# A change to a kernel

A Trainium2 kernel in raw Bass. Each change is traced through the code before it is run; then its result is given, and at the end why.

## The inputs

From the reference program:

~~~python
kernel_name = 'mk_recurrent_d1_jaxref_r4_9cc255'
~~~

The reference program's inputs, by name, type and shape:

~~~text
L0_attn_u: float32 [8, 1024, 256]
L0_attn_D: float32 [256]
L0_attn_Lambda_re: float32 [64]
L0_attn_Lambda_im: float32 [64]
L0_attn_log_dt: float32 [256]
L0_attn_W_re: float32 [256, 64]
L0_attn_W_im: float32 [256, 64]
L0_ffn_w_gate: float32 [704, 256]
L0_ffn_w_up: float32 [704, 256]
L0_ffn_w_down: float32 [256, 704]
~~~

## The kernel

This version passes the check below. Parts that the changes do not touch are left out, as marked.

~~~python
from contextlib import ExitStack
import numpy as np
import concourse.bass as bass
from concourse import mybir
F32 = mybir.dt.float32
F16 = mybir.dt.float16
BF16 = mybir.dt.bfloat16
U32 = mybir.dt.uint32
ALU = mybir.AluOpType
ACT = mybir.ActivationFunctionType
AX_X = mybir.AxisListType.X
RMAX = bass.bass_isa.ReduceOp.max
P = 128
SEQS, LSEQ, H = 8, 1024, 256
NT = SEQS * LSEQ // P
NP = NT // 2
BPS = LSEQ // P
TAPS = 128
NS = 64
I = 704
BLK = 16
NB = I // BLK
XB = H // BLK
KT = H // P
RT = (I + P - 1) // P
NC11 = 2 * I // P
G8 = 8
EPS = 1e-5
TINY = 1e-12
SHRINK = 1.0 + 2.0 ** -22
XS = 2.0 ** 11
CS = 2.0 ** 8
MAGIC = 1.5 * 2.0 ** 23
SQ = 0.15625 * 2.0 ** 22
C0 = 1.375 * 2.0 ** 22
EXPONENT = 0x7F800000
class Steps:
    def __init__(self, eng, sem):
        self.eng, self.sem, self.n = eng, sem, 0
    def mark(self, ins):
        ins.then_inc(self.sem, 1)
        self.n = self.n + 1
        return ins
    def settle(self, upto=None):
        self.eng.wait_ge(self.sem, self.n if upto is None else upto)
def after(eng, sem, value):
    if not isinstance(value, int) or value > 0:
        eng.wait_ge(sem, value)
def build(nc, u, u_rev, D, Lre, Lim, logdt, Wre, Wim, wg, wu, wd, out):
    kpad = nc.dram_tensor("kpad", (H, 2, 3 * P), F16)
    u_t = u.rearrange("s l h -> (s l) h").rearrange("(t p) h -> p t h", p=P)
    urev = u_rev.rearrange("t p h -> p t h")
    out_t = out.rearrange("s l h -> (s l) h").rearrange("(t p) h -> p t h", p=P)
    with ExitStack() as ctx:
        ctx.enter_context(nc.allow_non_contiguous_dma(reason="a small load of D"))
        def sb(name, shape, dt):
            return ctx.enter_context(nc.sbuf_tensor(name, shape, dt))
        def sem(name):
            return ctx.enter_context(nc.semaphore(name))
        xh = sb("xh", [P, H, 2, NT], F16)
        gbuf = sb("gbuf", [P, NT, H], F32)
        wgu = sb("wgu", [P, 2, KT, 2 * I], F16)
        wdh = sb("wdh", [P, NC11, H], F16)
        wdl = sb("wdl", [P, RT, H], F16)
        id16 = sb("id16", [P, P], F16)
# ... lines 66 to 71 left out
        def carve(words):
            used[0] += words
            assert used[0] <= 14336
            return work[:, used[0] - words:used[0]]
        hbuf = [carve(2 * I) for _ in range(2)]
        rbuf = carve(I)
        hilo = [carve(2 * I).bitcast(F16).rearrange("p (t c) -> p t c", t=2) for _ in range(2)]
        sg = carve(I)
        hT = [carve(I).bitcast(F16).rearrange("p (c t) -> p c t", c=NC11) for _ in range(2)]
        tpl_words = [carve(4 * 2 * P) for _ in range(2)]
        tpl = [words.bitcast(F16).rearrange("p (r c) -> p r c", c=2 * P) for words in tpl_words]
        LOOP_ONLY = used[0]
# ... lines 84 to 92 left out
        d_bf, r_f16 = rbuf.bitcast(BF16), rbuf.bitcast(F16)
        xd_bf, xr_f16 = xr.bitcast(BF16), xr.bitcast(F16)
        su = [0]
        def small(words):
            su[0] += words
            assert su[0] <= 800
            return sm[:, su[0] - words:su[0]]
        HB, XH = slice(0, 2 * NB), slice(2 * NB, 2 * NB + 2 * XB)
        bm, s_, rs, fl = (small(2 * NB + 2 * XB) for _ in range(4))
        shi, slo = small(NB + XB).bitcast(BF16), small(NB + XB).bitcast(F16)
        mt, p2, ti = small(2), small(2), small(2)
        gsc = [small(2) for _ in range(2)]
        rs_c, nm_c = small(NT), small(NT)
        fin = [carved.rearrange("p (t h) -> p t h", t=4) for carved in (tpl_words[0], tpl_words[1], xin_words, xhl_words)]
        ps = ctx.enter_context(nc.psum_tensor("ps", [P, 4096], F32))
        p_gu = ps[:, 0:2 * I]
        p_hT = ps[:, 1536:1536 + I].bitcast(F16).rearrange("p (c t) -> p c t", c=NC11)
        p_dn = ps[:, 2560:3072].rearrange("p (t h) -> p t h", t=2)
        p_cv = ps[:, 3072:3584].rearrange("p (c t) -> p c t", c=G8)
        p_xT = ps[:, 3584:4096].bitcast(F16).rearrange("p (t c k) -> p t c k", t=2, c=4)
        yv = xh[:, :, :, :].rearrange("p h a t -> p (h a t)").bitcast(F32).rearrange(
            "p (g t c) -> p g t c", g=H // G8, c=G8)
        s_small = sem("s_small")
        s_wn = sem("s_wn")
        s_d = sem("s_d")
        s_w = sem("s_w")
        s_xa = [sem(f"s_xa{i}") for i in range(4)]
        s_const = sem("s_const")
        dve_n = sem("dve_n")
        act_n = sem("act_n")
# ... lines 123 to 189 left out
        hl_v = sem("hl_v")
        hT_p = sem("hT_p")
        hT_a = sem("hT_a")
        dn_p = sem("dn_p")
        g_a = sem("g_a")
# ... lines 195 to 197 left out
        f_l = sem("f_l")
        f_out = [sem(f"f_out{i}") for i in range(4)]
        RW = RT * H
        WW = 2 * RW + 2 * I
        scr = [0]
        def scratch(words):
            scr[0] += words
            assert scr[0] <= LOOP_ONLY - 2 * H
            return work[:, scr[0] - words:scr[0]]
# ... lines 207 to 240 left out
        W_MATS = ((0, nbk), (nbk, 2 * nbk), (2 * nbk, WW // BLK))
# ... lines 242 to 249 left out
        def scaled(m):
            a, b = W_MATS[m]
            return wbk[:, a:b], wbm[:, a:b].rearrange("p (b o) -> p b o", o=1).to_broadcast([P, b - a, BLK])
        C_GATE, C_FLOOR, C_DOWN, C_CONV, C_ROUND = range(5)
# ... lines 254 to 264 left out
        NF = NT // 4
        S_CONV, S_OUT = NP // 4, NP // 4 * 3
        PEEL = 4
        FIRST = (NP - 2 - S_OUT) * 2 + 2
        @block.sync
        def _(sp):
            def load_x(p, par):
                after(sp, x_n, p - 1)
                sp.dma_start(xin[par], u_t[:, bass.ds(p * 2, 2), :]).then_inc(x_in[par], 16)
            sp.dma_start(dt, bass.AP(logdt.tensor, logdt.offset, [[0, P], [1, H]])).then_inc(s_small, 16)
            for m, w in enumerate((Lre, Lim)):
                dst = (lre, lim)[m]
                for half in range(2):
                    sp.dma_start(dst[64 * half:64 * half + 64, :], w.rearrange("(n o) -> n o", o=1)).then_inc(s_small, 16)
            for m, w in enumerate((Wre, Wim)):
                for half in range(2):
# ... lines 281 to 284 left out
            for m, w in enumerate((wg, wu)):
                base = wraw[:, m * RW:(m + 1) * RW].rearrange("p (t k) -> p t k", k=H)
                sp.dma_start(base[:, 0:RT - 1, :], w[0:(RT - 1) * P, :].rearrange("(t p) k -> p t k", p=P)).then_inc(s_w, 16)
                sp.dma_start(base[0:I - (RT - 1) * P, RT - 1, :], w[(RT - 1) * P:I, :]).then_inc(s_w, 16)
            sp.dma_start(wraw[:, 2 * RW:].rearrange("p (t i) -> p t i", t=2),
                         wd.rearrange("(t p) i -> p t i", p=P)).then_inc(s_w, 16)
            for i in range(4):
                sp.dma_start(gbuf[:, 16 * i:16 * i + 16, :], urev[:, 16 * i:16 * i + 16, :]).then_inc(s_xa[i], 16)
            for p in range(2):
                load_x(p, p)
            load_x(2, 0)
            sp.wait_ge(k_zero, 1)
            for lo in (0, 2 * P - 1):
                w = P - 1 if lo == 0 else P
                sp.dma_start(kpad.ap()[:, :, lo:lo + w].rearrange("(p a) b i -> p (a b) i", p=P),
                             zero.bitcast(F16).rearrange("p (r i) -> p r i", i=P)[:, :, 0:w]).then_inc(k_pad, 16)
            def store_filter():
                sp.wait_ge(k_split, 2)
                for part, src in enumerate((kh, kl)):
                    for a in range(8):
                        sp.dma_start(
                            bass.AP(kpad, part * 3 * P + P - 1 + 16 * a, [[6 * P, 16], [16 * 6 * P, 16], [1, 16]]),
                            src[a::8, :].rearrange("p (g b) -> p g b", b=16)).then_inc(k_dram, 16)
            def load_t(n, par):
                after(sp, cv_h, n - 1)
                sp.dma_start(tpl[par], bass.AP(kpad, n * (4 * 6 * P), [[1, P], [3 * P, 8], [1, 2 * P]])
                             ).then_inc(t_in[par], 16)
            def final_in(n, par):
                sp.dma_start(fin[par], u_t[:, bass.ds(n * 4, 4), :]).then_inc(f_in[par], 16)
            def final_out(n, par):
                sp.wait_ge(f_m, n + 1)
                sp.dma_start(out_t[:, bass.ds(n * 4, 4), :], fin[par]).then_inc(f_out[par], 16)
            def finals(n):
                for par in range(2):
                    final_out(n + par, par)
                for par in range(2):
                    sp.wait_ge(f_out[par], n * 8 + 16)
                    final_in(n + 2 + par, par)
            for it in range(PEEL):
# ... lines 324 to 346 left out
            for n in range(2):
                final_in(n, n)
            for it in range(S_OUT, NP - 1):
                if it + 3 < NP:
                    load_x(it + 3, (it + 3) % 2)
                n = 2 * (it - S_OUT)
                if it < NP - 2:
                    finals(n)
                else:
                    sp.wait_ge(x_n, NP)
                    final_in(FIRST, 2)
                    sp.wait_ge(x_tp, NP)
                    final_in(FIRST + 1, 3)
                    for par in range(2):
                        final_out(n + par, par)
            for par in range(2):
                sp.wait_ge(f_l, par + 1)
                sp.dma_start(out_t[:, 4 * (FIRST + par):4 * (FIRST + par + 1), :], fin[2 + par]).then_inc(f_out[2 + par], 16)
            for par in range(2):
                sp.wait_ge(f_out[par], 16 * (FIRST // 2))
                sp.wait_ge(f_out[2 + par], 16)
        @block.gpsimd
        def _(pool):
            own = Steps(pool, pool_n)
            nc.gpsimd.memset(dk, 0.0).then_inc(s_const, 1)
            for t in (id16[:], id32):
                own.mark(nc.gpsimd.memset(t, 0.0))
                own.settle()
                own.mark(nc.gpsimd.affine_select(out=t, in_=t, compare_op=ALU.not_equal, fill=1.0, base=0,
                                                 pattern=[[-1, P]], channel_multiplier=1))
            own.mark(nc.gpsimd.memset(flip, 0.0))
            own.settle()
            own.mark(nc.gpsimd.affine_select(out=flip, in_=flip, compare_op=ALU.not_equal, fill=1.0, base=1 - P,
# ... lines 380 to 389 left out
            pool.wait_ge(k_zero, 1)
            def h_inverse(p, par):
                pool.wait_ge(rs_ok, p + 4)
                hb = hbuf[par][:, I:2 * I].rearrange("p (j b) -> p j b", j=BLK)
                nc.gpsimd.tensor_tensor(hb, hb, rs[:, NB:2 * NB].rearrange("p (o b) -> p o b", o=1).to_broadcast([P, BLK, NB]),
                                        ALU.mult).then_inc(v_p, 1)
            def x_inverse(p):
                pool.wait_ge(rs_ok, p + 1)
                v = xn.rearrange("p (t j b) -> p t j b", t=2, j=BLK)
                sc = rs[:, XH].rearrange("p (t o b) -> p t o b", t=2, o=1).to_broadcast([P, 2, BLK, XB])
                nc.gpsimd.tensor_tensor(v, v, sc, ALU.mult).then_inc(x_v, 1)
            def x_round(p):
                pool.wait_ge(x_e, p - 1)
                nc.gpsimd.tensor_tensor(xn, xe, xn, ALU.subtract).then_inc(x_ra, 1)
                pool.wait_ge(x_ra, p - 1)
                nc.gpsimd.tensor_tensor(xr_f16, xe, xn, ALU.subtract).then_inc(x_r, 1)
            def x_parts(p, par):
                pool.wait_ge(x_r, p + 1)
                pool.wait_ge(lo_ok, p + 1)
                after(pool, x_tp, p - 1)
                r = xr_f16.rearrange("p (t j b) -> p t j b", t=2, j=BLK)
                for part, sc in enumerate((shi, slo)):
                    o = xhl[par][:, :, part * H:(part + 1) * H].rearrange("p t (j b) -> p t j b", j=BLK)
                    nc.gpsimd.tensor_tensor(
                        o, r, sc[:, XH].rearrange("p (t o b) -> p t o b", t=2, o=1).to_broadcast([P, 2, BLK, XB]),
                        ALU.mult).then_inc(x_hl, 1)
            def a_low(g):
                pool.wait_ge(a_hi, g + 1)
                nc.gpsimd.tensor_tensor(xh[:, :, 1, bass.ds(g * 4, 4)].rearrange("p h t -> p t h"),
                                        gbuf[:, bass.ds(g * 4, 4), :],
                                        xh[:, :, 0, bass.ds(g * 4, 4)].rearrange("p h t -> p t h"), ALU.subtract
                                        ).then_inc(a_lo, 1)
            def final(n, par):
                pool.wait_ge(g_a, n * 4 + 4)
                g4 = gbuf[:, bass.ds(n * 4, 4), :]
                gc = g4.rearrange("p t (g c) -> p t g c", c=G8)
                nc.gpsimd.tensor_tensor(gc, gc, yv[:, :, bass.ds(n * 4, 4), :].rearrange("p g t c -> p t g c"),
                                        ALU.mult).then_inc(f_p, 1)
                pool.wait_ge(f_p, n + 1)
                pool.wait_ge(f_in[par], (n - par) * 8 + 16)
                nc.gpsimd.tensor_tensor(fin[par], fin[par], g4, ALU.add).then_inc(f_m, 1)
            def step(it, par, x, ch, a2=False, out=False):
                if ch and not out:
                    h_inverse(it - 1, 1 - par)
                if x:
                    x_inverse(it + 2)
                if out:
                    final(2 * (it - S_OUT), 0)
                if a2:
                    x_round(it + 2)
                if x:
                    x_parts(it + 2, par)
                if a2:
                    a_low(it * 2)
                if out:
                    final(2 * (it - S_OUT) + 1, 1)
# ... lines 446 to 461 left out
            pool.wait_ge(k_af, 1)
            nc.gpsimd.memset(sd_lo[:, :, I:RT * P], 0.0).then_inc(w_pad, 1)
            pool.wait_ge(w_sc, 1)
            pool.wait_ge(w_rp, 2)
            q, sc = scaled(2)
            nc.gpsimd.tensor_tensor(q, q, sc, ALU.mult).then_inc(w_d, 1)
            x_inverse(0)
            x_parts(0, 0)
            x_inverse(1)
            x_parts(1, 1)
            for it in range(PEEL):
                step(it, it % 2, True, it >= 1, a2=True)
                if it == 0:
                    pool.wait_ge(k_max, 1)
                    nc.gpsimd.partition_all_reduce(mxo[:, 3:4], mxi[:, 3:4], P, RMAX).then_inc(k_all, 1)
            with pool.Fori(0, (S_CONV - PEEL) // 2) as q:
                for par in range(2):
                    step(q * 2 + (PEEL + par), par, True, True, a2=True)
            with pool.Fori(0, (S_OUT - S_CONV) // 2) as q:
                for par in range(2):
                    step(q * 2 + (S_CONV + par), par, True, True)
            pool.wait_ge(cv_e, H // G8)
            for it in range(S_OUT, NP + 1):
                step(it, it % 2, it < NP - 2, it >= NP - 1, out=it < NP - 1)
        @block.scalar
        def _(act):
            def a_scale(g):
                for t in range(4):
                    tile = gbuf[:, bass.ds(g * 4 + t, 1), :].rearrange("p o h -> p (o h)")
                    ins = nc.scalar.activation(tile, tile, ACT.Identity, scale=rs_c[:, bass.ds(g * 4 + t, 1)],
                                               bias=nm_c[:, bass.ds(g * 4 + t, 1)])
                ins.then_inc(a_xs, 1)
            def a_high(g, count):
                act.wait_ge(a_xs, count)
                nc.scalar.activation(xh[:, :, 0, bass.ds(g * 4, 4)].rearrange("p h t -> p t h"),
                                     gbuf[:, bass.ds(g * 4, 4), :], ACT.Copy).then_inc(a_hi, 1)
            def x_norm(p, par):
                act.wait_ge(x_in[par], (p - par) * 8 + 16)
                after(act, x_r, p)
                for t in range(2):
                    ins = nc.scalar.activation(
                        xn[:, t * H:(t + 1) * H].rearrange("p (j b) -> p b j", j=BLK),
                        xin[par][:, t, :].rearrange("p (b j) -> p b j", j=BLK), ACT.Identity,
                        scale=rstd[:, bass.ds(p * 2 + t, 1)], bias=nmr[:, bass.ds(p * 2 + t, 1)])
                ins.then_inc(x_n, 1)
            def x_square(p, plus=False):
                act.wait_ge(x_v, p + 1)
                after(act, x_hl, p * 2)
                nc.scalar.activation(xd_bf, xn, ACT.Square, scale=float(SQ ** 0.5)).then_inc(x_sq, 1)
                if plus:
                    act.wait_ge(x_sq, p + 1)
                    nc.scalar.activation(xe, xd_bf, ACT.Identity, bias=con[:, C_ROUND:C_ROUND + 1]).then_inc(x_e, 1)
            def x_copy(p, par):
                act.wait_ge(x_tp, p + 1)
                after(act, gu_p, p * 2 - 2)
                nc.scalar.copy(xT[par], p_xT).then_inc(x_tc, 1)
            def h_copy(n, par):
                act.wait_ge(hT_p, n + 1)
                after(act, dn_p, n - 1)
                nc.scalar.copy(hT[par], p_hT).then_inc(hT_a, 1)
            def silu_gate(m):
                act.wait_ge(gu_p, m + 1)
                after(act, h_v, m)
                nc.scalar.activation(sg, p_gu[:, 0:I], ACT.Silu, scale=con[:, C_GATE:C_GATE + 1]).then_inc(sg_a, 1)
            def silu_out(n, t, par):
                act.wait_ge(dn_p, n + 1)
                nc.scalar.activation(gbuf[:, bass.ds(n, 1), :].rearrange("p o h -> p (o h)"), p_dn[:, t, :], ACT.Silu,
                                     scale=gsc[par][:, t:t + 1]).then_inc(g_a, 1)
            def square(p, par):
                after(act, hl_v, p)
                for t, done in enumerate((v_v, v_p)):
                    act.wait_ge(done, p + 1)
                    nc.scalar.activation(d_bf[:, t * I:t * I + I], hbuf[par][:, t * I:t * I + I], ACT.Square,
                                         scale=float(SQ ** 0.5)).then_inc(sq_a, 1)
            def y_copy(c8):
                act.wait_ge(cv_h, c8 * 2 + 2)
                nc.scalar.activation(yv[:, bass.ds(c8, 1), :, :].rearrange("p o t c -> p (o t) c"),
                                     p_cv.rearrange("p c t -> p t c"), ACT.Copy,
                                     scale=con[:, C_CONV:C_CONV + 1]).then_inc(cv_e, 1)
            def step(it, par, xs, xt, gu, ch, td, a2=False, cv=False):
                if td:
                    h_copy(it * 2 - 4, 0)
                if a2:
                    a_scale(it * 2)
                if gu:
                    silu_gate(it * 2)
                if ch:
                    square(it - 1, 1 - par)
                if td:
                    if a2:
                        act.wait_ge(a_lo, it - 1)
                        act.wait_ge(a_lv, it - 1)
                    silu_out(it * 2 - 4, 0, par)
                if xs > 0:
                    x_square(it + 2, a2)
                if a2:
                    a_high(it * 2, it + (NT // 8 + 1))
                    a_high(it * 2 + 1, it + (NT // 8 + 1))
                if cv:
                    y_copy(it * 2 - 2 * S_CONV)
                if td:
                    h_copy(it * 2 - 3, 1)
                if gu:
                    silu_gate(it * 2 + 1)
                if xt:
                    x_copy(it + 1, 1 - par)
                if xs > 1:
                    x_norm(it + 3, 1 - par)
                if td:
                    silu_out(it * 2 - 3, 1, par)
                if cv:
                    y_copy(it * 2 - 2 * S_CONV + 1)
            act.wait_ge(s_small, 16 * 5)
            nc.scalar.activation(dt, dt, ACT.Exp).then_inc(k_exp, 1)
            nc.scalar.activation(lre, lre, ACT.Exp).then_inc(k_exp, 1)
# ... lines 577 to 603 left out
            for m in range(2):
                act.wait_ge(w_g, m + 1)
                nc.scalar.copy(gu_hi[m], gu_src[m]).then_inc(w_h, 1)
            act.wait_ge(w_d, 1)
            for k in range(2):
                nc.scalar.copy(dn_hi[k], dn_src).then_inc(w_h, 1)
            def weights_out(n0, n1):
                for n in range(n0, n1, 2):
                    act.wait_ge(w_tr, n + 1)
                    src, dst = w_out[n]
                    nc.scalar.copy(dst, src).then_inc(w_ca, 1)
            act.wait_ge(k_pad, 32)
            x_norm(1, 1)
# ... lines 617 to 630 left out
            act.wait_ge(con_ok, 1)
            with act.Fori(0, (S_OUT - S_CONV) // 2) as q:
                for par in range(2):
                    step(q * 2 + (S_CONV + par), par, 2, True, True, True, True, cv=True)
            with act.Fori(0, (NP - 4 - S_OUT) // 2) as q:
                for par in range(2):
                    step(q * 2 + (S_OUT + par), par, 2, True, True, True, True)
            step(NP - 4, 0, 2, True, True, True, True)
            step(NP - 3, 1, 1, True, True, True, True)
            step(NP - 2, 0, 0, True, True, True, True)
            step(NP - 1, 1, 0, False, True, True, True)
            step(NP, 0, 0, False, False, True, True)
            step(NP + 1, 1, 0, False, False, False, True)
        @block.vector
        def _(dve):
            own = Steps(dve, dve_n)
            V = nc.vector
            def a_low(g):
                dve.wait_ge(a_hi, g + 1)
                V.tensor_tensor(xh[:, :, 1, bass.ds(g * 4, 4)].rearrange("p h t -> p t h"),
                                gbuf[:, bass.ds(g * 4, 4), :],
                                xh[:, :, 0, bass.ds(g * 4, 4)].rearrange("p h t -> p t h"), ALU.subtract
                                ).then_inc(a_lv, 1)
            def scales(p, par, x, ch):
                cols = slice(0 if ch else 2 * NB, 2 * NB + 2 * XB if x else 2 * NB)
                if x:
                    dve.wait_ge(x_n, p + 4)
                    own.mark(V.tensor_reduce(bm[:, XH].rearrange("p (t b) -> p t b", t=2),
                                             xn.rearrange("p (t j b) -> p t b j", t=2, j=BLK),
                                             AX_X, ALU.max, apply_absolute_value=True))
                if ch:
                    dve.wait_ge(h_v, p * 2 + 2)
                    own.mark(V.tensor_reduce(bm[:, HB].rearrange("p (t b) -> p t b", t=2),
                                             hbuf[par].rearrange("p (t j b) -> p t b j", t=2, j=BLK),
                                             AX_X, ALU.max, apply_absolute_value=True))
                after(dve, x_hl, p * 2 + 6 if x else 2 * NP)
                own.settle()
                own.mark(V.scalar_tensor_tensor(rs[:, cols], bm[:, cols], SHRINK / 6.0, fl[:, cols], ALU.mult, ALU.max))
                rs_done = own.n
                own.mark(V.scalar_tensor_tensor(s_[:, cols], bm[:, cols], 1.0 / 6.0, fl[:, cols], ALU.mult, ALU.max))
                own.settle(rs_done)
                V.reciprocal(rs[:, cols], rs[:, cols]).then_inc(rs_ok, 1)
                return cols
            def h_inverse(p, par, both):
                own.settle()
                own.mark(V.tensor_reduce(mt, s_[:, HB].rearrange("p (t b) -> p t b", t=2), AX_X, ALU.max))
                dve.wait_ge(rs_ok, p + 4)
                hb = hbuf[par].rearrange("p (t j b) -> p t j b", t=2, j=BLK)
                for t, done in enumerate((v_v, v_p)[0:2 if both else 1]):
                    V.tensor_tensor(hb[:, t], hb[:, t], rs[:, NB * t:NB * t + NB].rearrange("p (o b) -> p o b", o=1)
                                    .to_broadcast([P, BLK, NB]), ALU.mult).then_inc(done, 1)
                own.settle()
                own.mark(V.tensor_scalar(p2.bitcast(U32), mt.bitcast(U32), EXPONENT, None, ALU.bitwise_and))
            def h_powers(p, par):
                own.settle()
                own.mark(V.reciprocal(ti, p2))
                after(dve, g_a, p * 2 - 2)
                own.mark(V.tensor_scalar(gsc[par], p2, con[:, C_DOWN:C_DOWN + 1], None, ALU.mult))
            def h_normalise(seen):
                own.settle(seen)
                sh = s_[:, HB].rearrange("p (t b) -> p t b", t=2)
                own.mark(V.tensor_tensor(sh, sh, ti.rearrange("p (t o) -> p t o", o=1).to_broadcast([P, 2, NB]), ALU.mult))
            def scale_hi(cols, seen):
                own.settle(seen)
                own.mark(V.tensor_scalar(shi[:, cols], s_[:, cols], XS, None, ALU.mult))
            def scale_lo(cols, seen):
                own.settle(seen)
                V.scalar_tensor_tensor(slo[:, cols], s_[:, cols], XS, shi[:, cols], ALU.mult, ALU.subtract).then_inc(lo_ok, 1)
            def x_round_a(p):
                dve.wait_ge(x_sq, p + 1)
                own.mark(V.scalar_tensor_tensor(xn, xd_bf, C0, xn, ALU.add, ALU.subtract))
            def x_round_b(seen):
                own.settle(seen)
                V.scalar_tensor_tensor(xr_f16, xd_bf, C0, xn, ALU.add, ALU.subtract).then_inc(x_r, 1)
            def h_round_a(p, par, t):
                dve.wait_ge(sq_a, p * 2 + 1 + t)
                v, d = hbuf[par][:, I * t:I * t + I], d_bf[:, I * t:I * t + I]
                own.mark(V.scalar_tensor_tensor(v, d, C0, v, ALU.add, ALU.subtract))
            def h_round_b(par, t, seen):
                own.settle(seen)
                v, d = hbuf[par][:, I * t:I * t + I], d_bf[:, I * t:I * t + I]
                own.mark(V.scalar_tensor_tensor(r_f16[:, I * t:I * t + I], d, C0, v, ALU.add, ALU.subtract))
            def x_scales(p):
                cols = scales(p - 3, 0, True, False)
                scale_hi(cols, own.n)
                scale_lo(cols, own.n)
            def x_round(p):
                x_round_a(p)
                x_round_b(own.n)
            def h_mult(m, t, par):
                dve.wait_ge(sg_a, m + 1)
                V.tensor_tensor(hbuf[par][:, t * I:(t + 1) * I], sg, p_gu[:, I:2 * I], ALU.mult).then_inc(h_v, 1)
            def h_parts(p, par):
                own.settle()
                dve.wait_ge(lo_ok, p + 4)
                after(dve, hT_p, p * 2 - 2)
                r = r_f16.rearrange("p (t j b) -> p t j b", t=2, j=BLK)
                for part, sc in enumerate((shi[:, HB], slo[:, HB])):
                    ins = V.tensor_tensor(
                        hilo[par][:, :, part * I:(part + 1) * I].rearrange("p t (j b) -> p t j b", j=BLK), r,
                        sc.rearrange("p (t o b) -> p t o b", t=2, o=1).to_broadcast([P, 2, BLK, NB]), ALU.mult)
                    own.mark(ins) if part == 0 else ins.then_inc(hl_v, 1)
            own.mark(V.memset(fl[:, XH], TINY))
            own.mark(V.memset(fl[:, HB], 0.0))
            own.mark(V.memset(wraw[64:128, RW - H:RW], 0.0))
            V.memset(wraw[64:128, 2 * RW - H:2 * RW], 0.0).then_inc(s_const, 1)
            for r, (a, b) in enumerate(((0.25, 0.0), (0.25, 0.5), (0.5, 0.75))):
                own.mark(V.memset(phi[0:64, r:r + 1], a))
                own.mark(V.memset(phi[64:128, r:r + 1], b))
            own.mark(V.memset(phi[:, 3:4], MAGIC))
            own.mark(V.memset(con[:, C_ROUND:C_ROUND + 1], C0))
            own.settle()
            dve.wait_ge(k_exp, 2)
# ... lines 744 to 766 left out
            for m, (a, b) in enumerate(W_MATS):
                ins = V.tensor_reduce(mxi[:, m:m + 1], wbm[:, a:b], AX_X, ALU.max)
                own.mark(ins) if m < 2 else ins.then_inc(w_max, 1)
            dve.wait_ge(k_wn, 1)
            V.tensor_copy(wt, ps[:, 0:512].rearrange("p (m h) -> p m h", m=2)).then_inc(k_wt, 1)
            def statistics(i):
                dve.wait_ge(s_xa[i], 16)
                for t in range(NT // 4 * i, NT // 4 * (i + 1)):
                    own.mark(V.bn_stats(stt[:, t * 6:t * 6 + 6], gbuf[:, t, :]))
# ... lines 776 to 786 left out
            own.settle()
            V.tensor_tensor(va, va, rq, ALU.add).then_inc(v_ok, 1)
            def powers(cols):
                own.mark(V.tensor_scalar(mxo[:, cols], mxo[:, cols], 1e-30, None, ALU.max))
                own.settle()
                own.mark(V.tensor_scalar(mp2[:, cols].bitcast(U32), mxo[:, cols].bitcast(U32), EXPONENT, None,
                                         ALU.bitwise_and))
                own.settle()
                own.mark(V.reciprocal(minv[:, cols], mp2[:, cols]))
# ... lines 796 to 802 left out
            for m, (a, b) in enumerate(W_MATS):
                ins = V.tensor_scalar(wbm[:, a:b], wbm[:, a:b], minv[:, m:m + 1], XS, ALU.mult, ALU.mult)
                own.mark(ins) if m < 2 else ins.then_inc(w_sc, 1)
            dve.wait_ge(q_ok, 1)
            own.mark(V.reciprocal(rq, sq0))
# ... lines 808 to 819 left out
            dve.wait_ge(rn_ok, 1)
            V.tensor_scalar(nm_c, rn_r[:, NT:2 * NT], CS, None, ALU.mult).then_inc(nm_ok, 1)
            dve.wait_ge(fl_ok, 1)
            own.mark(V.tensor_copy(rstd[:], ps[:, 0:NT]))
            V.tensor_copy(nmr[:], ps[:, NT:2 * NT]).then_inc(ln_ok, 1)
            dve.wait_ge(k_aw, 2)
            a1, a2 = uu[:, 16:24, :], uu[:, 24:32, :]
# ... lines 827 to 836 left out
            x_scales(0)
            V.scalar_tensor_tensor(up, up_d, C0, up, ALU.add, ALU.subtract).then_inc(w_r, 1)
            for m, done in enumerate((w_rp, w_r)):
                dve.wait_ge(done, 1)
                q, sc = scaled(m)
                V.tensor_tensor(q, q, sc, ALU.mult).then_inc(w_g, 1)
            x_round(0)
            dve.wait_ge(k_af, 1)
            for m, (lo, src, hi) in enumerate(((gu_lo[0], gu_src[0], gu_hi[0]), (gu_lo[1], gu_src[1], gu_hi[1]),
                                               (dn_lo, dn_src, dn_hi[0]))):
                dve.wait_ge(w_h, m + 1)
                V.tensor_tensor(lo, src, hi, ALU.subtract).then_inc(w_lo, 1)
            dve.wait_ge(w_lo, 3)
            dve.wait_ge(w_h, 4)
# ... lines 851 to 858 left out
            def weights_out(n0, n1):
                for n in range(n0, n1, 2):
                    dve.wait_ge(w_tr, n + 1)
                    src, dst = w_out[n]
                    V.tensor_copy(dst, src).then_inc(w_cp, 1)
            weights_out(0, 8)
            x_round(1)
# ... lines 866 to 868 left out
            def split_filter():
                dve.wait_ge(k_all, 1)
                powers(slice(3, 4))
                own.settle()
                V.tensor_scalar(con[:, C_CONV:C_CONV + 1], mp2[:, 3:4], 1.0 / (XS * CS), None, ALU.mult).then_inc(con_ok, 1)
                own.mark(V.tensor_scalar(kt, kt, minv[:, 3:4], XS, ALU.mult, ALU.mult))
                own.settle()
                V.tensor_copy(kh, kt).then_inc(k_split, 1)
                dve.wait_ge(k_split, 1)
                V.tensor_tensor(kl, kt, kh, ALU.subtract).then_inc(k_split, 1)
            def step(it, par, x, gu, ch, a2=False, both=False):
                p, pp = it - 1, 1 - par
                cols = scales(p, pp, x, ch)
                if ch:
                    h_inverse(p, pp, both)
                if gu:
                    h_mult(it * 2, 0, par)
                if ch:
                    h_powers(p, pp)
                    ti_done = own.n
                    h_round_a(p, pp, 0)
                    a0 = own.n
                    h_normalise(ti_done)
                s_done = own.n
                if ch:
                    h_round_a(p, pp, 1)
                    a1 = own.n
                scale_hi(cols, s_done)
                hi_done = own.n
                if x and not a2:
                    x_round_a(it + 2)
                x_done = own.n
                scale_lo(cols, hi_done)
                if ch:
                    h_round_b(pp, 0, a0)
                if x and not a2:
                    x_round_b(x_done)
                if ch:
                    h_round_b(pp, 1, a1)
                if ch:
                    h_parts(it - 1, 1 - par)
                if a2:
                    a_low(it * 2 + 1)
                if gu:
                    h_mult(it * 2 + 1, 1, par)
# ... lines 914 to 928 left out
            a2_marks = own.n - start
            def loop(s0, s1, a2, both):
                start = own.n
                per_step = a2_marks if a2 else a2_marks + 1
                with dve.Fori(0, (s1 - s0) // 2) as q:
                    for par in range(2):
                        own.n = q * (2 * per_step) + (start + par * per_step)
                        step(q * 2 + (s0 + par), par, True, True, True, a2, both)
                own.n = start + per_step * (s1 - s0)
            loop(PEEL, S_CONV, True, False)
            loop(S_CONV, S_OUT, False, False)
            loop(S_OUT, NP - 2, False, True)
            step(NP - 2, 0, False, True, True, both=True)
            step(NP - 1, 1, False, True, True)
            step(NP, 0, False, False, True)
            dve.wait_ge(cv_e, H // G8)
            for par in range(2):
                n = FIRST + par
                dve.wait_ge(g_a, 4 * n + 4)
                g4 = gbuf[:, 4 * n:4 * n + 4, :]
                gc = g4.rearrange("p t (g c) -> p t g c", c=G8)
                own.mark(V.tensor_tensor(gc, gc, yv[:, :, 4 * n:4 * n + 4, :].rearrange("p g t c -> p t g c"), ALU.mult))
                own.settle()
                dve.wait_ge(f_in[2 + par], 16)
                V.tensor_tensor(fin[2 + par], fin[2 + par], g4, ALU.add).then_inc(f_l, 1)
        @block.tensor
        def _(pe):
            T = nc.tensor
            pe.wait_ge(s_wn, 16 * 4)
            pe.wait_ge(k_zero, 1)
            for m in range(2):
                for t in range(2):
                    last = T.transpose(ps[:, 256 * m + 128 * t:256 * m + 128 * t + 128], wn[:, m, t, :], id32)
            last.then_inc(k_wn, 1)
            pe.wait_ge(rn_ok, 1)
            pe.wait_ge(k_wt, 1)
            T.matmul(ps[:, 0:2 * NT], flip, rn_r, start=True, stop=True).then_inc(fl_ok, 1)
            pe.wait_ge(k_af, 1)
            pe.wait_ge(ln_ok, 1)
            for g in range(16):
                last = T.matmul(ps[:, 256 * g:256 * g + 256],
                                amat[:, 16 * g:16 * g + 16, :].rearrange("p h a -> p (h a)"),
                                fmat[:, 16 * g:16 * g + 16, :].rearrange("p h b -> p (h b)"), start=True, stop=True)
                if g % 4 == 3:
                    last.then_inc(k_mm, 1)
            pe.wait_ge(k_free, 4)
            for n in range(8):
                mat, part, k = n // 4, n // 2 % 2, n % 2
                pe.wait_ge(w_lo, mat + 1)
                src = (st_hi, st_lo)[part].rearrange("p (m t k c) -> p m t k c", m=2, t=RT, k=KT)
                dst = ps[:, 512 * n:512 * n + I // 2].bitcast(F16)
                for t in range(RT):
                    w = min(P, I - t * P)
                    last = T.transpose(dst[:, t * P:t * P + w], src[0:w, mat, t, k, :], id16[0:w, 0:w])
                last.then_inc(w_tr, 1)
            pe.wait_ge(w_lo, 3)
            pe.wait_ge(w_pad, 1)
            for n in range(5):
                sem_out, count = (w_ca, n // 2 + 1) if n % 2 else (w_cp, n // 2 + 1)
                pe.wait_ge(sem_out, count)
                src, c0, chunks = (sd_hi, 4 * n, NC11) if n < 3 else (sd_lo, 4 * (n - 3), RT)
                dst = ps[:, 512 * n:512 * n + 512].bitcast(F16).rearrange("p (c h) -> p c h", h=H)
                for c in range(c0, min(c0 + 4, chunks)):
                    for t in range(2):
                        last = T.transpose(dst[:, c - c0, t * P:t * P + P], src[:, t, c * P:c * P + P], id16[:])
                last.then_inc(w_tr, 1)
            pe.wait_ge(w_cp, 7)
            pe.wait_ge(w_ca, 6)
            def x_transpose(p, par):
                pe.wait_ge(x_hl, p * 2 + 2)
                after(pe, x_tc, p)
                for t in range(2):
                    for c in range(4):
                        last = T.transpose(p_xT[:, t, c, :], xhl[par][:, t, c * P:c * P + P], id16[:])
                last.then_inc(x_tp, 1)
            def gate_up(m, t, par, first):
                if first is not None:
                    pe.wait_ge(x_tc, first)
                after(pe, h_v, m)
                spans = [(0, 512), (512, 1024), (1024, 2 * I)]
                todo = [(0, 0), (0, 1), (1, 0), (1, 1), (2, 0), (3, 0)]
                for n, (c, part) in enumerate(todo):
                    for a, b in spans:
                        last = T.matmul(p_gu[:, a:b], xT[par][:, t, c, :], wgu[:, part, c % 2, a:b],
                                        start=(n == 0), stop=(n == len(todo) - 1))
                last.then_inc(gu_p, 1)
            def h_transpose(n, t, par):
                after(pe, hT_a, n)
                for c in range(NC11):
                    last = T.transpose(p_hT[:, c, :], hilo[par][:, t, c * P:c * P + P], id16[:])
                last.then_inc(hT_p, 1)
            def down(n, t):
                pe.wait_ge(hT_a, n + 1)
                after(pe, g_a, n - 1)
                for c in range(NC11):
                    T.matmul(p_dn[:, t, :], hT[t][:, c, :], wdh[:, c, :], start=(c == 0), stop=False)
                for c in range(RT):
                    last = T.matmul(p_dn[:, t, :], hT[t][:, c, :], wdl[:, c, :], start=False, stop=(c == RT - 1))
                last.then_inc(dn_p, 1)
            def conv(c8, half):
                pe.wait_ge(t_in[half], c8 * 16 + 16)
                if half == 0:
                    after(pe, cv_e, c8)
                for c in range(4):
                    col = xh[:, bass.ds(c8 * 8 + 4 * half + c, 1), :, :].rearrange("p o a t -> p (o a) t")
                    dst = p_cv[:, 4 * half + c, :]
                    dst1 = dst.rearrange("p (s b) -> p s b", b=BPS)[:, :, 1:BPS]
                    for n, (tp, xp) in enumerate(((0, 0), (0, 1), (1, 0))):
                        T.matmul(dst, tpl[half][:, 2 * c + tp, 0:P], col[:, xp, :],
                                 start=(n == 0), stop=False)
                    for n, (tp, xp) in enumerate(((0, 0), (0, 1), (1, 0))):
                        before = col[:, xp, :].rearrange("p (s b) -> p s b", b=BPS)[:, :, 0:BPS - 1]
                        last = T.matmul(dst1, tpl[half][:, 2 * c + tp, P:2 * P], before, start=False, stop=(n == 2))
                last.then_inc(cv_h, 1)
            def step(it, par, x, gu, td, cv=False):
                if td:
                    pe.wait_ge(hl_v, it - 1)
                    h_transpose(it * 2 - 4, 0, par)
                if gu:
                    gate_up(it * 2, 0, par, it + 1)
                if td:
                    down(it * 2 - 4, 0)
                if cv:
                    pe.wait_ge(a_lo, NT // 8)
                    pe.wait_ge(a_lv, NT // 8)
                    conv(it * 2 - 2 * S_CONV, 0)
                    conv(it * 2 - 2 * S_CONV, 1)
                if td:
                    h_transpose(it * 2 - 3, 1, par)
                if x:
                    x_transpose(it + 1, 1 - par)
                if gu:
                    gate_up(it * 2 + 1, 1, par, None)
                if td:
                    down(it * 2 - 3, 1)
                if cv:
                    conv(it * 2 - 2 * S_CONV + 1, 0)
                    conv(it * 2 - 2 * S_CONV + 1, 1)
            x_transpose(0, 0)
            for it in range(PEEL):
                step(it, it % 2, True, True, it >= 2)
            with pe.Fori(0, (S_CONV - PEEL) // 2) as q:
                for par in range(2):
                    step(q * 2 + (PEEL + par), par, True, True, True)
            with pe.Fori(0, (S_OUT - S_CONV) // 2) as q:
                for par in range(2):
                    step(q * 2 + (S_CONV + par), par, True, True, True, True)
            with pe.Fori(0, (NP - 2 - S_OUT) // 2) as q:
                for par in range(2):
                    step(q * 2 + (S_OUT + par), par, True, True, True)
            step(NP - 2, 0, True, True, True)
            step(NP - 1, 1, False, True, True)
            step(NP, 0, False, False, True)
            step(NP + 1, 1, False, False, True)
_INS = ["L0_attn_u", "L0_attn_D", "L0_attn_Lambda_re", "L0_attn_Lambda_im", "L0_attn_log_dt", "L0_attn_W_re",
        "L0_attn_W_im", "L0_ffn_w_gate", "L0_ffn_w_up", "L0_ffn_w_down"]
def kernel(**inputs):
    import concourse.bacc as bacc
    from concourse.bass_utils import run_bass_kernel_spmd
    nc = bacc.Bacc("TRN2", target_bir_lowering=False, num_devices=1)
    arrays, args = {}, []
    for name in _INS:
        a = np.ascontiguousarray(inputs[name])
        arrays[name] = a
        args.append(nc.dram_tensor(name, a.shape, mybir.dt.from_np(a.dtype), kind="ExternalInput").ap())
    rev = np.ascontiguousarray(arrays[_INS[0]].reshape(NT, P, H)[:, ::-1])
    arrays["u_rev"] = rev
    args.insert(1, nc.dram_tensor("u_rev", rev.shape, F32, kind="ExternalInput").ap())
    out = nc.dram_tensor("out", (SEQS, LSEQ, H), F32, kind="ExternalOutput").ap()
    build(nc, *args, out)
    r = run_bass_kernel_spmd(nc, [arrays], core_ids=[0])
    return r.results[0]["out"]
~~~

## The check

Each version is built for the chip and then run in the instruction-level simulator with its race detector on. The run must end, and the outputs must be finite and agree with the reference within bounds. A version can fail by a data race, a semaphore race, a deadlock, NaN or inf, wrong values, a read of memory that it has not written, or a refusal by the build. The simulator fills memory that was never written with NaN and refuses most reads of bytes that still belong to an earlier tile.

## Change 1, to the kernel above

~~~diff
--- before.py
+++ after.py
@@ -107,6 +107,7 @@
         ps = ctx.enter_context(nc.psum_tensor("ps", [P, 4096], F32))
         p_gu = ps[:, 0:2 * I]
         p_hT = ps[:, 1536:1536 + I].bitcast(F16).rearrange("p (c t) -> p c t", c=NC11)
+        p_hT2 = ps[:, 0:I].bitcast(F16).rearrange("p (c t) -> p c t", c=NC11)
         p_dn = ps[:, 2560:3072].rearrange("p (t h) -> p t h", t=2)
         p_cv = ps[:, 3072:3584].rearrange("p (c t) -> p c t", c=G8)
         p_xT = ps[:, 3584:4096].bitcast(F16).rearrange("p (t c k) -> p t c k", t=2, c=4)
@@ -359,12 +360,13 @@
                     final_in(FIRST + 1, 3)
                     for par in range(2):
                         final_out(n + par, par)
-            for par in range(2):
-                sp.wait_ge(f_l, par + 1)
-                sp.dma_start(out_t[:, 4 * (FIRST + par):4 * (FIRST + par + 1), :], fin[2 + par]).then_inc(f_out[2 + par], 16)
+            for n, (par, t0, t1) in enumerate(((0, 0, 4), (1, 0, 3), (1, 3, 4))):
+                sp.wait_ge(f_l, n + 1)
+                tile = 4 * (FIRST + par)
+                sp.dma_start(out_t[:, tile + t0:tile + t1, :], fin[2 + par][:, t0:t1, :]).then_inc(f_out[2 + par], 16)
             for par in range(2):
                 sp.wait_ge(f_out[par], 16 * (FIRST // 2))
-                sp.wait_ge(f_out[2 + par], 16)
+                sp.wait_ge(f_out[2 + par], 16 * (par + 1))
         @block.gpsimd
         def _(pool):
             own = Steps(pool, pool_n)
@@ -481,8 +483,8 @@
                 for par in range(2):
                     step(q * 2 + (S_CONV + par), par, True, True)
             pool.wait_ge(cv_e, H // G8)
-            for it in range(S_OUT, NP + 1):
-                step(it, it % 2, it < NP - 2, it >= NP - 1, out=it < NP - 1)
+            for it in range(S_OUT, NP):
+                step(it, it % 2, it < NP - 2, it == NP - 1, out=it < NP - 1)
         @block.scalar
         def _(act):
             def a_scale(g):
@@ -515,10 +517,10 @@
                 act.wait_ge(x_tp, p + 1)
                 after(act, gu_p, p * 2 - 2)
                 nc.scalar.copy(xT[par], p_xT).then_inc(x_tc, 1)
-            def h_copy(n, par):
+            def h_copy(n, par, src=p_hT):
                 act.wait_ge(hT_p, n + 1)
                 after(act, dn_p, n - 1)
-                nc.scalar.copy(hT[par], p_hT).then_inc(hT_a, 1)
+                nc.scalar.copy(hT[par], src).then_inc(hT_a, 1)
             def silu_gate(m):
                 act.wait_ge(gu_p, m + 1)
                 after(act, h_v, m)
@@ -554,13 +556,13 @@
                     silu_out(it * 2 - 4, 0, par)
                 if xs > 0:
                     x_square(it + 2, a2)
-                if a2:
-                    a_high(it * 2, it + (NT // 8 + 1))
-                    a_high(it * 2 + 1, it + (NT // 8 + 1))
                 if cv:
                     y_copy(it * 2 - 2 * S_CONV)
                 if td:
                     h_copy(it * 2 - 3, 1)
+                if a2:
+                    a_high(it * 2, it + (NT // 8 + 1))
+                    a_high(it * 2 + 1, it + (NT // 8 + 1))
                 if gu:
                     silu_gate(it * 2 + 1)
                 if xt:
@@ -640,7 +642,10 @@
             step(NP - 2, 0, 0, True, True, True, True)
             step(NP - 1, 1, 0, False, True, True, True)
             step(NP, 0, 0, False, False, True, True)
-            step(NP + 1, 1, 0, False, False, False, True)
+            for t in range(2):
+                h_copy(NT - 2 + t, t, (p_hT, p_hT2)[t])
+            for t in range(2):
+                silu_out(NT - 2 + t, t, 1)
         @block.vector
         def _(dve):
             own = Steps(dve, dve_n)
@@ -720,15 +725,17 @@
             def h_mult(m, t, par):
                 dve.wait_ge(sg_a, m + 1)
                 V.tensor_tensor(hbuf[par][:, t * I:(t + 1) * I], sg, p_gu[:, I:2 * I], ALU.mult).then_inc(h_v, 1)
-            def h_parts(p, par):
+            def h_parts(p, par, only=(0, 1)):
                 own.settle()
                 dve.wait_ge(lo_ok, p + 4)
                 after(dve, hT_p, p * 2 - 2)
-                r = r_f16.rearrange("p (t j b) -> p t j b", t=2, j=BLK)
+                t0, t1 = only[0], only[-1] + 1
+                r = r_f16.rearrange("p (t j b) -> p t j b", t=2, j=BLK)[:, t0:t1]
                 for part, sc in enumerate((shi[:, HB], slo[:, HB])):
+                    sc = sc.rearrange("p (t o b) -> p t o b", t=2, o=1)[:, t0:t1]
                     ins = V.tensor_tensor(
-                        hilo[par][:, :, part * I:(part + 1) * I].rearrange("p t (j b) -> p t j b", j=BLK), r,
-                        sc.rearrange("p (t o b) -> p t o b", t=2, o=1).to_broadcast([P, 2, BLK, NB]), ALU.mult)
+                        hilo[par][:, t0:t1, part * I:(part + 1) * I].rearrange("p t (j b) -> p t j b", j=BLK), r,
+                        sc.to_broadcast([P, t1 - t0, BLK, NB]), ALU.mult)
                     own.mark(ins) if part == 0 else ins.then_inc(hl_v, 1)
             own.mark(V.memset(fl[:, XH], TINY))
             own.mark(V.memset(fl[:, HB], 0.0))
@@ -940,17 +947,27 @@
             loop(S_OUT, NP - 2, False, True)
             step(NP - 2, 0, False, True, True, both=True)
             step(NP - 1, 1, False, True, True)
-            step(NP, 0, False, False, True)
+            p, par = NP - 1, 1
+            scales(p, par, False, True)
+            h_inverse(p, par, True)
+            h_powers(p, par)
+            h_normalise(own.n)
+            scale_hi(HB, own.n)
+            scale_lo(HB, own.n)
+            for t in range(2):
+                h_round_a(p, par, t)
+                h_round_b(par, t, own.n)
+                h_parts(p, par, (t,))
             dve.wait_ge(cv_e, H // G8)
-            for par in range(2):
-                n = FIRST + par
-                dve.wait_ge(g_a, 4 * n + 4)
-                g4 = gbuf[:, 4 * n:4 * n + 4, :]
+            for par, t0, t1 in ((0, 0, 4), (1, 0, 3), (1, 3, 4)):
+                tiles = slice(4 * (FIRST + par) + t0, 4 * (FIRST + par) + t1)
+                dve.wait_ge(g_a, tiles.stop)
+                g4 = gbuf[:, tiles, :]
                 gc = g4.rearrange("p t (g c) -> p t g c", c=G8)
-                own.mark(V.tensor_tensor(gc, gc, yv[:, :, 4 * n:4 * n + 4, :].rearrange("p g t c -> p t g c"), ALU.mult))
+                own.mark(V.tensor_tensor(gc, gc, yv[:, :, tiles, :].rearrange("p g t c -> p t g c"), ALU.mult))
                 own.settle()
                 dve.wait_ge(f_in[2 + par], 16)
-                V.tensor_tensor(fin[2 + par], fin[2 + par], g4, ALU.add).then_inc(f_l, 1)
+                V.tensor_tensor(fin[2 + par][:, t0:t1, :], fin[2 + par][:, t0:t1, :], g4, ALU.add).then_inc(f_l, 1)
         @block.tensor
         def _(pe):
             T = nc.tensor
@@ -1012,10 +1029,10 @@
                         last = T.matmul(p_gu[:, a:b], xT[par][:, t, c, :], wgu[:, part, c % 2, a:b],
                                         start=(n == 0), stop=(n == len(todo) - 1))
                 last.then_inc(gu_p, 1)
-            def h_transpose(n, t, par):
-                after(pe, hT_a, n)
+            def h_transpose(n, t, par, dst=p_hT):
+                after(pe, hT_a, n if dst is p_hT else n - 1)
                 for c in range(NC11):
-                    last = T.transpose(p_hT[:, c, :], hilo[par][:, t, c * P:c * P + P], id16[:])
+                    last = T.transpose(dst[:, c, :], hilo[par][:, t, c * P:c * P + P], id16[:])
                 last.then_inc(hT_p, 1)
             def down(n, t):
                 pe.wait_ge(hT_a, n + 1)
@@ -1079,7 +1096,11 @@
             step(NP - 2, 0, True, True, True)
             step(NP - 1, 1, False, True, True)
             step(NP, 0, False, False, True)
-            step(NP + 1, 1, False, False, True)
+            for t in range(2):
+                pe.wait_ge(hl_v, NP + t)
+                h_transpose(NT - 2 + t, t, 1, (p_hT, p_hT2)[t])
+            for t in range(2):
+                down(NT - 2 + t, t)
 _INS = ["L0_attn_u", "L0_attn_D", "L0_attn_Lambda_re", "L0_attn_Lambda_im", "L0_attn_log_dt", "L0_attn_W_re",
         "L0_attn_W_im", "L0_ffn_w_gate", "L0_ffn_w_up", "L0_ffn_w_down"]
 def kernel(**inputs):
~~~

### Trace

1. The hunks in order.
- `p_hT2 = ps[:, 0:I]`: a new f16 view over banks 0 and 1.
- sync tail: three output DMAs on `f_l` 1..3. `f_out[3]` now reaches 32.
- gpsimd: the `it = NP` trip is dropped.
- scalar: `h_copy` gains `src`. `a_high` moves behind `y_copy` and `h_copy`. The last step becomes copy, copy, silu, silu.
- vector: `h_parts` gains `only`. The last step is opened up into two halves, and the final multiply/add is split 4+3+1.
- tensor: `h_transpose` gains `dst`. The last step becomes transpose, transpose, down, down.
Constants: NT=64, NP=32, S_CONV=8, S_OUT=24, FIRST=14.

2. Sync tail. Is every `f_l` matched? DVE increments it three times and the waits are 1, 2, 3. `f_out[2]` gets 16 and `f_out[3]` gets 32, waited at `16 * (par + 1)`. Two DMAs share `f_out[3]`, but only the full 32 is waited on. Their tile ranges 60..62 and 63 are disjoint.

3. Gpsimd. For it=31, `h_inverse(30, 0)` remains, and the one for p=31 is gone. DVE calls `h_inverse(p, par, True)` with p=31, which scales both halves and increments `v_v` and `v_p`. Could DVE's `v_p` increment meet ACT's wait for p=30? DVE's step 31 first waits `sq_a >= 62` in `h_round_a(30, ., 1)`, and that follows ACT's wait `v_p >= 31`. The increments are therefore ordered, and `square(31)` finds 32.

4. The `a_high` move. At it=2, ACT waits in `h_copy(1, 1)` for `hT_p >= 2`. PE reaches that transpose after gate_up(4), which needs `h_v >= 4` and `x_tc >= 3`, then down(0). `h_v` 4 comes from DVE step 1, whose `a_low(3)` needs `a_hi >= 4` from ACT step 1. At a middle trip, it=6, `h_v >= 12` comes from DVE step 5, with `a_hi >= 12` from ACT step 5. No transpose in the current trip needs the current trip's `a_hi`, so no cycle forms. The gbuf groups that `a_high` reads are still waited on through `a_xs`.

5. The DVE tail, p=31, par=1. `scales` waits `h_v >= 64`, its own last h_mult. `rs_ok` and `lo_ok` both reach 35 = p+4. `h_powers` waits `g_a >= 60`, so gsc[1] from p=29 has been consumed. `h_normalise(own.n)`, `scale_hi` and `scale_lo` each settle on their predecessor. Does `scale_lo` overwrite slo while h_parts(30) still reads it? The removed interleaving had a `sq_a` wait before it. Here `h_v >= 64` comes from `h_mult(63, ...)`, issued behind both h_parts(30) instructions. The PSUM page of the Trainium skill calls the VectorE queue strict FIFO, and the single-semaphore counts in `Steps` rely on the same order, so that read is covered.

6. The half-sized `h_parts`. d_bf and r_f16 alias rbuf. With t=0, r covers f16 elements 0..703. ACT's second square writes elements 704..1407, so they do not meet. `h_round_b` settles on `h_round_a`, and `h_parts` settles again. For `only=(1,)` the shapes are hilo [P,1,16,44], r [P,1,16,44] and sc broadcast to [P,1,16,44], which agree. hilo[1] was last read by transposes 58 and 59, and `after(dve, hT_p, 60)` covers them. `hl_v` goes 31, 32, 33, and PE waits for 32 and then 33.

7. `p_hT2`. Who last used banks 0 and 1? gate_up(63), silu_gate(63) and h_mult(63). The second transpose waits `hl_v >= 33`, which follows h_mult(63) on DVE, which itself followed `sg_a >= 64`. Eleven chunks of 64 words fill 0..703; eight fit in bank 0 and three in bank 1, so none crosses a bank. The first transpose waits `hT_a >= 62`, so p_hT in banks 3 and 4 is free. Copying 62 from banks 3/4 while 63 is written into banks 0/1 touches different banks. Copy 63 waits `hT_p >= 64`. This buffer is safe.

8. `p_dn = ps[:, 2560:3072]` with t=2 puts both [P,256] halves in bank 5, because words 2560..3071 are exactly one 2 KiB bank. How was t=0's read kept apart from t=1's write? In the old order, for n=60 and 61, ACT issues h_copy(60), silu_out(60), h_copy(61), silu_out(61). PE's down(61) waits `hT_a >= 62`, raised by h_copy(61), which stands behind silu_out(60) on ACT. That copy supplied the ordering. The explicit `after(pe, g_a, n - 1)` asks only for 60 there, not 61.

9. The new order on ACT: h_copy(62), h_copy(63), silu_out(62), silu_out(63). PE:
- down(62, 0): `hT_a >= 63`, `g_a >= 61`.
- down(63, 1): `hT_a >= 64`, `g_a >= 62`.
ACT's silu_out(62) waits `dn_p >= 63`, reads `p_dn[:, 0, :]` and raises `g_a` to 63. `hT_a` 64 is now raised before silu_out(62), so it no longer says anything about that read. `g_a >= 62` is satisfied by silu_out(61). Nothing holds down(63) until silu_out(62) has read bank 5.

10. Do they overlap in practice? down(62) issues 11+6=17 matmuls after copy 62. Copy 63 can finish during that time. When dn_p reaches 63, ACT starts reading columns 0..255 of bank 5 on all 128 partitions, while PE goes straight on to 17 matmuls writing columns 256..511 of the same bank and partitions. The bytes are disjoint. The Trainium skill's PSUM page says a TensorE write together with a ScalarE read in one bank and quadrant raises a collision even at disjoint columns, and that the hardware does not arbitrate.

11. Does the start flag also harm the sum? down(63) begins with `start=True`, which clears bits across bank 5, but the t=0 group is closed and its data stays. Values by themselves would be right, so the fault is the access conflict.

12. The final DVE work. `g_a` waits are 60, 63 and 64, matching tiles 56..59, 60..62 and 63. The multiply is settled before each add, and `f_in[3] >= 16` covers fin[3]. The earlier DMA reads tiles 0..2 of fin[3] while the last add writes tile 3, so the ranges are disjoint. gsc[1] is ordered to ACT through hl_v, hT_p and dn_p.

13. Weighing. The new `p_hT2`, the split h_parts and the semaphore totals close. The one open place is bank 5 at the end: silu_out(62) reading against down(63) writing, with the ordering once given by h_copy's position removed. Both are released around the same moment, so the meeting is expected on ordinary schedules. The forecast is a PSUM bank conflict, a data race. The remaining doubt is whether disjoint columns of one bank are flagged.

Verdict before the run: it fails with a data race (chance of passing: 19 in 100).

### Result

The version failed with a data race.

~~~text
PsumBankConflict: PSUM bank conflict (core 0): Activation READ(ps) and the earlier PE WRITE(ps) both use PSUM bank 5, partitions 0-31, and nothing orders them: the earlier instruction is PE instruction #4839 and engine Activation is only synchronized with PE instructions through #4822.
Prior Instruction I-5364 :  PE Matmult out=[dt.float32@ps_set+2816:[[4096, 128], [1, 256]]] in=[dt.float16@wdl_set+1280:[[1536, 128], [1, 256]], dt.float16@work_set+16128:[[28672, 128], [1, 128]]] start_tensor_calc=False stop_tensor_calc=True tile_size=(128, 128) tile_position=(0, 0)  update:S[dn_p]++1
Current Instruction I-1901 : ACT Activation wait:S[dn_p]>=63 out=[dt.float32@gbuf_set+15872:[[16384, 128], [1, 256]]] in=[dt.float32@ps_set+2560:[[4096, 128], [1, 256]], 0, dt.float32@sm_set+608:[[800, 128], [1, 1]], 0] func=ActivationFunctionType.Silu  update:S[g_a]++1
~~~

## Trying a fix

Steps 8 to 10 found this fault. The message pairs Activation I-1901, `silu_out(62)` waiting `dn_p>=63` and reading from ps word 2560, with PE I-5364, the last matmul of `down(63)` at ps word 2816. Both are bank 5; `g_a >= 62` does not cover that read.

~~~diff
--- before.py
+++ after.py
@@ -1101,4 +1101,5 @@
                 h_transpose(NT - 2 + t, t, 1, (p_hT, p_hT2)[t])
             for t in range(2):
+                pe.wait_ge(g_a, NT - 2 + t)
                 down(NT - 2 + t, t)
 _INS = ["L0_attn_u", "L0_attn_D", "L0_attn_Lambda_re", "L0_attn_Lambda_im", "L0_attn_log_dt", "L0_attn_W_re",
~~~

`down(63)` now waits `g_a >= 63`, raised by `silu_out(62)`, which needs only `dn_p >= 63` from `down(62)`. No cycle forms, and both transposes and both copies keep their new order. The wait for 62 before `down(62)` is met by `silu_out(61)`. Later increments of `g_a` depend on the downs behind these waits. What remains untested is the end: the last activations, the 4+3+1 final work and its DMAs, whose counts and ranges close. Chance of passing: 92 in 100.

The patched version passed the check.

The run confirms that ordering `down(63)` behind `silu_out` 62 is enough for the check; the patched version was not run on a chip. This is a cure: the wait for 63 is the missing order, while the wait for 62 only repeats one that `hT_a >= 63` already carried. It gives up the overlap of `down(63)` with `silu_out` 62. Writing `after(pe, g_a, n)` in `down` would supply the same order; that form was not run.

## Why change 1 failed

The deciding rule, stated by the Trainium skill's PSUM page and enforced by the check, is that two engines may not use one bank and quadrant at once, even at disjoint columns. Before the change `silu_out` t=0 stood before the second `h_copy` on ACT, so `hT_a` carried the order into `down`. If the two overlap, a chip raises `PSUM_COLLISION` and the reader mostly gets wrong data; not run.

The trace in hindsight. Steps 8 to 10 decided it, and they hold. Recounted: words 2560..3071 are bank 5; `g_a` waits of 61 and 62 in the two last `down` calls; 17 matmuls in each; `hl_v` 32 and 33; DVE waits of 60, 63 and 64. Step 13's doubt, whether disjoint columns are flagged, is settled: they are. In step 4 the first-trip part likely leans on ACT and DVE peel lines that are left out, and the middle trip on the ACT loop for trips 4 to 7, left out too. The patched version keeps the `a_high` move, `p_hT2` and the split tail, so the check accepts them together.

To carry over. When copies and activations are reordered on one engine, list each PSUM bank that they use and find which semaphore orders the next access to it by another engine, here the next matmul. A wait on a copy that stood behind the activation may have carried that order only by the copy's position in the queue.
